# A change to a kernel

A Trainium2 kernel in raw Bass. Each change is traced through the code before it is run; then its result is given, and at the end why.

## The inputs

From the reference program:

~~~python
kernel_name = 'mk_gnn_ffn_d2_gnn_r16_5592f5'
~~~

The reference program's inputs, by name, type and shape:

~~~text
x: float32 [3125, 256]
src: int32 [103125]
dst: int32 [103125]
L0_gnn_W: float32 [4, 64, 256]
L0_gnn_att: float32 [4, 128]
L0_ffn_sW1: float32 [256, 256]
L0_ffn_sb1: float32 [256]
L0_ffn_sW2: float32 [256, 128]
L0_ffn_sb2: float32 [128]
L0_ffn_sW3: float32 [128, 256]
L0_ffn_sb3: float32 [256]
L0_ffn_eW1: float32 [4, 256, 128]
L0_ffn_eb1: float32 [4, 128]
L0_ffn_eW2: float32 [4, 128, 64]
L0_ffn_eb2: float32 [4, 64]
L0_ffn_eW3: float32 [4, 64, 256]
L0_ffn_eb3: float32 [4, 256]
L0_ffn_gW: float32 [256, 4]
L0_ffn_gb: float32 [4]
L1_gnn_W1: float32 [256, 256]
L1_gnn_b1: float32 [256]
L1_gnn_W2: float32 [256, 256]
L1_gnn_b2: float32 [256]
L1_gnn_a: float32 [1]
L1_ffn_attention_mask: float32 [8, 1, 1, 256]
L1_ffn_wr: float32 [256, 1]
L1_ffn_br: float32 [1]
L1_ffn_w1: float32 [256, 1024]
L1_ffn_b1: float32 [1024]
L1_ffn_w2: float32 [1024, 256]
L1_ffn_b2: float32 [256]
~~~

## The kernel

This version passes the check below. Parts that the changes do not touch are left out, as marked.

~~~python
import concourse.bass as bass
from concourse import mybir
from contextlib import ExitStack, contextmanager
import itertools
FP32 = mybir.dt.float32
BF16 = mybir.dt.bfloat16
FP32R = mybir.dt.float32r
I32 = mybir.dt.int32
ALU = mybir.AluOpType
ACT = mybir.ActivationFunctionType
AXX = mybir.AxisListType.X
N = 3125
P = 125
T = N // P
U = 5
F = 256
KF = F // 128
# ... lines 18 to 35 left out
QB = U * P
# ... lines 37 to 45 left out
SPLIT = ((0, 112), (112, P))
TOPK = N // 2 - 1
BITS = 4
NQ = 2 ** BITS
NR = 32 // BITS
# ... lines 51 to 56 stand in the diff
def scope(nc, k=None):
    with ExitStack() as ctx:
        own = ExitStack()
        sems = []
        def sb(name, shape, dt):
            return ctx.enter_context(nc.sbuf_tensor(name, shape, dt))
        def pb(name, shape, dt):
            return ctx.enter_context(nc.psum_tensor(name, shape, dt))
        def sem(name):
            sems.append(own.enter_context(nc.semaphore(name)))
            return sems[-1]
        yield sb, pb, sem
# ... lines 69 to 107 left out
def setup_phase(k):
    nc = k.nc
    with scope(nc) as (sb, pb, sem):
# ... lines 111 to 135 left out
def edges_and_projection_phase(k):
    nc = k.nc
    v, a, t_, g = nc.vector, nc.scalar, nc.tensor, nc.gpsimd
# ... lines 139 to 141 left out
    with scope(nc, k) as (sb, pb, sem):
        X = k.X
        zs = k.arena[:, :].bitcast(FP32).rearrange("p (t s) -> p t s", t=T)[:, :, 0:HEADS * D1]
        HT = sb("hT_batch", [128, 2, KF, QB], FP32)
# ... lines 146 to 160 left out
        wide = sb("es_wide", [P, HEADS], FP32)
# ... lines 162 to 203 left out
        pads_set, loaded, consts = sem("pads_set"), sem("loaded"), sem("consts")
# ... lines 205 to 457 left out
                def transposes(i):
                    for b, tiles in enumerate(BANKS):
                        if i:
                            pe.wait_ge(ht_ready, 3 * (i - 1) + b + 1)
                        pe.wait_ge(h_ready, U * i + tiles[-1] + 1)
                        for s, u in enumerate(tiles):
                            for q in range(KF):
                                last = t_.transpose(ps_t[:, b, (s * KF + q) * P:(s * KF + q + 1) * P],
                                                    X[:, i * U + u, q * 128:(q + 1) * 128], k.ident[0:P, 0:P])
                        last.then_inc(t_ready, 1)
# ... lines 468 to 530 left out
def copy_cut_act(a, cut, ps):
    for out, piece in cut_pieces(cut, ps):
        a.activation(out, piece, ACT.Copy)
HB = [(0, 1, 2), (3, 4)]
# ... lines 535 to 541 stand in the diff
def zrows(k):
    return k.arena[:, :].rearrange("p (t h e s) -> p t h e s", t=T, h=HEADS, e=2)
def count_phase(k):
    nc = k.nc
    v, a, t_ = nc.vector, nc.scalar, nc.tensor
    with scope(nc, k) as (sb, pb, sem):
        hots = U * U * 2 * P * 2
# ... lines 549 to 572 stand in the diff
                top_b = k.top[:, :].unsqueeze(1).to_broadcast([P, T, HEADS])
                v.tensor_tensor(out=src_exp[:, :, :, 0], in0=k.es[:, :, :], in1=top_b, op=ALU.subtract)
# ... lines 575 to 578 left out
                v.tensor_scalar(k.dst_exp[:, :, :, 1], u_dst[:, :, :], 0.01, None, ALU.mult)
                v.drain()
                v.tensor_tensor(out=m_dst[:, :, :], in0=u_dst[:, :, :], in1=k.dst_exp[:, :, :, 1], op=ALU.max)
                v.drain()
                v.tensor_tensor(out=k.dst_exp[:, :, :, 0], in0=u_dst[:, :, :], in1=m_dst[:, :, :], op=ALU.subtract)
# ... lines 584 to 616 left out
                with dve.Fori(1, T) as i:
# ... lines 618 to 620 left out
                dve.wait_ge(blk_done, U * T + U)
                for m in range(EARLY):
                    dve.wait_ge(k.mask_done, sum(GROUPS[m]))
                    upper_kinds(k, m)
                    v.drain()
                    lower_kinds(k, m).then_inc(k.kinds_done, GROUPS[m][1])
# ... lines 627 to 633 stand in the diff
                a.activation(src_exp[:, :, :, :], src_exp[:, :, :, :], ACT.Exp)
                a.activation(k.dst_exp[:, :, :, :], k.dst_exp[:, :, :, :], ACT.Exp)
                a.drain().then_inc(exps_done, 1)
                def hist_out(j, w, u):
                    act.wait_ge(hist_done, U * (U * j + w) + u + 1)
                    for b, groups in enumerate(HB):
                        n = len(groups) * G
                        last = a.activation(
# ... lines 642 to 653 stand in the diff
                def second_part(t):
                    act.wait_ge(rest_done, t + 1)
                    a.activation(zpart(t, 1), rest[:, :, :, :], ACT.Copy).then_inc(second_done, 1)
# ... lines 657 to 672 stand in the diff
                    act.wait_ge(blk_stored, 32 * (j + 1))
                    tile(j, 0)
                    with act.Fori(1, U if j < U - 1 else U - EARLY) as w:
                        tile(j, w)
                act.wait_ge(k.ed_first, 32)
                act.wait_ge(blk_stored, 32 * U + 32)
# ... lines 679 to 686 stand in the diff
                    pe.wait_ge(hot_done, U * i + u + 1)
                    pe.wait_ge(blk_done, U * i + u + 1 - BACK[u] + U)
                    for b, groups in enumerate(HB):
                        for s, gg in enumerate(groups):
                            for c in range(2):
                                last = t_.matmul(ps[0:P, PAIR[u], b, s * P:(s + 1) * P],
# ... lines 693 to 736 stand in the diff
                            sp.dma_start(k.counts[:, j * QB:(j + 1) * QB].rearrange("(t p) d -> p t d", p=P)[lo_:hi_],
                                         blk[j % 2][lo_:hi_, :, :]).then_inc(blk_stored, 16)
def more_windows_phase(k, r):
    nc = k.nc
    v, t_, g = nc.vector, nc.tensor, nc.gpsimd
    with scope(nc) as (sb, pb, sem):
# ... lines 743 to 746 left out
        win, rel, rq_i, rq_f = (k.kinds_mem[:, c * 2 * keys:(c + 1) * 2 * keys].bitcast(I32 if c == 2 else FP32).rearrange("p (u w) -> p u w", u=U)
# ... lines 748 to 781 left out
def store_last_block(k, sp):
    for lo_, hi_ in SPLIT:
        sp.dma_start(k.counts[:, (U - 1) * QB:N].rearrange("(t p) d -> p t d", p=P)[lo_:hi_],
                     k.blk[lo_:hi_, :, :]).then_inc(k.blk_stored, 16)
def clear_low_phase(k):
    nc = k.nc
    with scope(nc) as (sb, pb, sem):
        zero = k.kinds_mem[:, 0:N]
        zero_set, cleared = sem("zero_set"), sem("cleared")
        with nc.Block() as block:
# ... lines 792 to 795 left out
            @block.sync
# ... lines 797 to 803 stand in the diff
                with sp.Fori(0, T) as t:
                    sp.dma_start(k.counts_low[bass.ds(t * P, P), :], zero[:, :]).then_inc(cleared, 16)
                sp.wait_ge(cleared, 16 * T)
def more_counts_phase(k):
    nc = k.nc
    v, t_ = nc.vector, nc.tensor
    with scope(nc) as (sb, pb, sem):
        acc = k.kinds_mem[:, 0:2 * N].bitcast(FP32).rearrange("p (t c) -> p t c", t=T)
        high, low = (k.kinds_mem[:, (2 + c) * N:(3 + c) * N].rearrange("p (t c) -> p t c", t=T) for c in range(2))
        hots = U * P * 2
        row_hot, col_hot = (k.kinds_all[:, 4 * N + c * hots:4 * N + (c + 1) * hots].rearrange("p (u r c) -> p u r c", u=U, c=2) for c in range(2))
        ps = pb("m_ps", [128, 2, 512], FP32)
        in_done, hot_done, hist_done, sum_done, stored = sem("m_in"), sem("m_hot"), sem("m_hist"), sem("m_sum"), sem("m_stored")
        def tile(counts, i):
            return counts.rearrange("(t p) d -> p t d", p=P)[:, :, bass.ds(i * P, P)]
        with nc.Block() as block:
            @block.sync
            def _(sp):
                sp.sem_inc(stored, 32)
                with sp.Fori(0, T) as i:
                    sp.wait_ge(stored, 32 * (i + 1))
                    sp.dma_start(high[:, :, :], tile(k.counts, i)).then_inc(in_done, 16)
                    sp.dma_start(low[:, :, :], tile(k.counts_low, i)).then_inc(in_done, 16)
                    sp.wait_ge(sum_done, i + 1)
                    sp.dma_start(tile(k.counts, i), high[:, :, :]).then_inc(stored, 16)
                    sp.dma_start(tile(k.counts_low, i), low[:, :, :]).then_inc(stored, 16)
                sp.wait_ge(stored, 32 * (T + 1))
# ... lines 831 to 854 left out
            def _(pe):
                with pe.Fori(0, T) as i:
                    for u in range(U):
                        pe.wait_ge(hot_done, U * i + u + 1)
                        for b, groups in enumerate(HB):
                            for s, gg in enumerate(groups):
                                for c in range(2):
# ... lines 862 to 868 stand in the diff
        tile = k.kinds_mem[:, 0:N].rearrange("p (t c) -> p t c", t=T)
        tr, absent, junk = (k.kinds_mem[:, c * N:(c + 1) * N] for c in range(1, 4))
# ... lines 871 to 892 stand in the diff
                    pe.wait_ge(tile_in, 16 * (i + 1))
                    for t in range(T):
                        last = t_.matmul(ps[0:P, t // TQ, (t % TQ) * P:(t % TQ + 1) * P], tile[:, t, :], k.ident_bf[0:P, 0:P],
                                         start=True, stop=True)
                    last.then_inc(tr_psum, 1)
            @block.vector
            def _(dve):
                if with_max:
                    dve.wait_ge(es_loaded, 16 * HEADS)
                with dve.Fori(0, T) as i:
                    dve.wait_ge(tr_psum, i + 1)
# ... lines 904 to 918 left out
                    v.nop().then_inc(tr_done, 1)
# ... lines 920 to 923 left out
def gat_attend_phase(k, name, planes):
    nc = k.nc
    v, a, t_ = nc.vector, nc.scalar, nc.tensor
# ... lines 927 to 930 left out
    with scope(nc) as (sb, pb, sem):
        ec = k.es_mask
        has = sb(name + "has_edge", [P, T, HEADS], FP32)
# ... lines 934 to 950 left out
        act_passed = sem(name + "act_passed")
# ... lines 952 to 1107 left out
GROUPS = ((0, 4), (4, 4), (8, 4), (12, 4), (16, 4), (20, 5))
# ... lines 1109 to 1112 left out
    first = 4 * (m % RING)
# ... lines 1114 to 1140 left out
def gat_separable_phase(k):
    nc = k.nc
    v, a, t_ = nc.vector, nc.scalar, nc.tensor
    NM = len(GROUPS)
# ... lines 1145 to 1151 left out
    with scope(nc, k) as (sb, pb, sem):
# ... lines 1153 to 1157 left out
        num, den = k.num, k.den
# ... lines 1159 to 1163 left out
        cnt_in = [sem(f"cnt_in{m}") for m in range(NM)]
        ed_in = [sem(f"ed_in{h}") for h in range(HEADS)]
        mask_done, kinds_done, group_done = k.mask_done, k.kinds_done, sem("group_done")
        bank_done, slope_done, bank_free = sem("bank_done"), sem("slope_done"), sem("bank_free")
        act_passed = sem("act_passed")
        def data(b):
            return (b + U - 1) % U
        with nc.Block() as block:
# ... lines 1172 to 1175 left out
            def _(sp):
                sp.sem_inc(group_done, NM - 1)
                sp.sem_inc(bank_free, 2 * U)
# ... lines 1179 to 1183 left out
                def load_cnt(j, m):
                    t0, n = GROUPS[m]
                    for lo_, hi_ in SPLIT:
                        sp.dma_start(cnt[lo_:hi_, t0:t0 + n, :],
                                     k.counts.rearrange("(t p) d -> p t d", p=P)[lo_:hi_, t0:t0 + n, bass.ds(j * QB, QB)]).then_inc(cnt_in[m], 16)
                sp.wait_ge(mask_done, T)
                sp.wait_ge(k.blk_stored, 32 * U + 32)
                store_last_block(k, sp)
                sp.wait_ge(mask_done, 2 * T)
                for lo_, hi_ in SPLIT:
                    sp.dma_start(k.X[lo_:hi_, :, :], k.x.rearrange("(t p) f -> p t f", p=P)[lo_:hi_]).then_inc(x_in, 16)
                sp.wait_ge(k.blk_stored, 32 * U + 64)
                with sp.Fori(1, U) as b:
                    for h in range(HEADS - 1):
                        sp.wait_ge(mask_done, T * (HEADS * (b - 1) + h + 1))
                        load_ed(b - 1, h)
                    for m in range(NM):
                        if m == NM - 2:
                            sp.wait_ge(mask_done, T * HEADS * b)
                            load_ed(b - 1, HEADS - 1)
                        sp.wait_ge(kinds_done, T * (HEADS * b - 1) + sum(GROUPS[m]))
                        load_cnt(b - 1, m)
            @block.scalar
            def _(act):
                def scaled(b, h, some):
                    q = HEADS * b + h
                    for u in some:
                        pos = ORDER.index(u)
                        act.wait_ge(bank_free, U * q + U + pos + 1)
                        act.sem_inc(act_passed, 1)
                        act.wait_ge(bank_done, U * q + pos + 1)
                        act.sem_inc(act_passed, 1)
                        a.activation(slope[:, u, :], ps[0:P, BANK[h % 2][u], WP:WP + W3], ACT.Copy,
                                     scale=k.dst_exp[:, bass.ds(U * data(b) + u, 1), h, 1:2].rearrange("p a e -> p (a e)")).then_inc(slope_done, 1)
                def masks(b, h, m, part, first):
# ... lines 1219 to 1227 stand in the diff
                    if part[0] == 0 and m == RING - 1:
                        if not (first and h == 0):
                            act.wait_ge(bank_done, U * (HEADS * b + h))
                            act.sem_inc(act_passed, 1)
                    elif part[0] == 0:
                        act.wait_ge(group_done, (NM - 1) * (HEADS * b + h) + (m + RING + 1 if m < RING else m - RING + NM))
                        act.sem_inc(act_passed, 1)
                    for s in range(*part):
                        mask_tile(k, h, t0 + s, slots_of(m)[0] + s).then_inc(mask_done, 1)
                def block_masks(b, first):
                    for h in range(HEADS):
                        before = None if first and h == 0 else (b, h - 1) if h else (b - 1, HEADS - 1)
# ... lines 1240 to 1253 left out
            def _(dve):
                def make_kinds(b, h, m):
# ... lines 1256 to 1259 left out
                    dve.wait_ge(mask_done, T * q + t0 + n)
                    above = upper_kinds(k, m)
                    if m == WHOLE and h in WHOLE_HEADS:
                        above.then_inc(kinds_done, n)
                        return
                    v.drain()
                    lower_kinds(k, m).then_inc(kinds_done, n)
# ... lines 1267 to 1281 left out
                def block_kinds(b, first):
                    for h in range(HEADS):
                        before = None if first and h == 0 else (b, h - 1) if h else (b - 1, HEADS - 1)
# ... lines 1285 to 1345 left out
def moe_phase(k):
    nc = k.nc
    v, a, t_ = nc.vector, nc.scalar, nc.tensor
# ... lines 1349 to 1356 left out
    with scope(nc, k) as (sb, pb, sem):
        H = sb("h_moe", [P, U, F], FP32)
        HT = sb("hT_moe", [128, KF, QB], FP32)
# ... lines 1360 to 1419 left out
        with nc.Block() as block:
            @block.sync
            def _(sp):
# ... lines 1423 to 1438 left out
                    sp.dma_start(b3[r * E1:r * E1 + EX, :], wr["L0_ffn_eb3"]).then_inc(b3_in, 16)
                    sp.dma_start(b3[r * E1 + EX:(r + 1) * E1, :], wr["L0_ffn_sb3"].rearrange("(a f) -> a f", a=1)).then_inc(b3_in, 16)
# ... lines 1441 to 1447 stand in the diff
            @block.gpsimd
            def _(pool):
# ... lines 1450 to 1683 left out
            def _(pe):
                def transposes(i, first):
                    for b, tiles in enumerate(BANKS):
                        if not first and b == 0:
                            pe.wait_ge(share_out, 2 * PAIRS * i)
                        pe.wait_ge(h_ready, U * i + tiles[-1] + 1)
                        for s, u in enumerate(tiles):
                            for q in range(KF):
                                last = t_.transpose(ps_t[:, b, (s * KF + q) * P:(s * KF + q + 1) * P],
                                                    H[:, u, q * 128:(q + 1) * 128], k.ident[0:P, 0:P])
                        last.then_inc(t_ready, 1)
                def layers(i, first=False):
                    def free(m):
# ... lines 1697 to 1813 left out
SURE = TOPK - QB - (TOPK - QB) % P
SURE_T = T - U
NTS = SURE // P
# ... lines 1817 to 1820 left out
    def __init__(self, sb, sem, name, tiles, take, groups, memory=None):
        self.T, self.take, self.NT = tiles, take, groups
# ... lines 1823 to 1851 left out
        self.mask_done, self.mask_psum = sem(name + "mask_done"), sem(name + "mask_psum")
# ... lines 1853 to 1889 left out
def choice_places(dve, v, k, s, pos, ids, memory_free=lambda: None):
# ... lines 1891 to 1893 left out
    v.drain().then_inc(s.mask_done, 1)
# ... lines 1895 to 1930 left out
def choice_masks(pe, t_, k, s):
    pe.wait_ge(s.mask_done, 1)
# ... lines 1933 to 1935 left out
def choice_ids(pe, t_, s):
    for t in range(s.T):
        if t % 2 == 0 and t // 2 in s.parts:
            pe.wait_ge(s.hot_done, s.parts.index(t // 2) + 1)
# ... lines 1940 to 1946 stand in the diff
    NS = U * len(counts)
# ... lines 1948 to 1954 stand in the diff
    Q_LAST = 4 * U - 1
    COUNTS_AT = ((0, 13), (0, 17), (0, 20), (0, 24), (1, 4), (1, 9), (1, 14), (1, 19)) if len(counts) == 1 else ()
# ... lines 1957 to 1962 stand in the diff
        pa, ring, rstd, c_in = k.pa, k.ring, k.rstd, k.c_in
        pb_ = sb(name + "parts_b", [P, T, X2], FP32R)
        ROWS = [pa, pb_, pa, pb_]
        wide = sb(name + "wide", [P, RF, QB], FP32R)
        tmp = sb(name + "tmp", [P, U, F], FP32)
        spare_mem = sb(name + "meansT", [128, U * F], FP32)
        meansT = spare_mem[:, 0:KF * QB].rearrange("p (q c) -> p q c", q=KF)
# ... lines 1970 to 1974 left out
        resid_last = raw
# ... lines 1976 to 1985 stand in the diff
        slope = k.slope
        st = sb(name + "bn_st", [P, U, 6], FP32)
        mv = sb(name + "bn_mv", [P, U, 2], FP32)
        ps = pb(name + "ps", [128, U, 512], FP32)
        ps_w = pb(name + "ps_w", [128, 3, 512], FP32)
        s1.put_sums(ps_w[0:P, 0, 0:NR * NQ], ps_w[0:P, 2, 0:4 * SURE_T], ps_w[0:P, 1, 0:2 * NTS])
        b_in, w_in, next_in = sem(name + "b_in"), sem(name + "w_in"), sem(name + "next_in")
        wide_done, wide_used, sum_done, c_out = (sem(name + "wide_done"), sem(name + "wide_used"), sem(name + "sum_done"),
# ... lines 1994 to 2001 left out
        weights_done, x_stored = sem(name + "weights_done"), sem(name + "x_stored")
# ... lines 2003 to 2021 stand in the diff
                            counts_in(0, 0, s)
                    with sp.Fori(1 if n == 0 else 0, U if n < 3 else U - 2) as i:
                        for s in range(NS):
                            counts_in(n, i, s)
                for i in range(U - 2, U):
                    for part in range(len(LAST)):
                        for s in range(NS):
# ... lines 2029 to 2035 left out
            def _(pool):
# ... lines 2037 to 2057 left out
                for i in range(U - 1):
# ... lines 2059 to 2062 left out
                    pool.dma_start(rows_of_block(k.x_dram, i)[:, :, F:XR], k.stat[:, tiles, :]).then_inc(x_stored, 16)
# ... lines 2064 to 2067 left out
                pool.wait_ge(wide_done, TB * chunk_of(U, 0) + RB * U)
# ... lines 2069 to 2075 left out
            def _(pe):
                def sums_across(n, i, after):
                    rows = ROWS[n]
                    q = U * n + i
                    for s in range(NS):
# ... lines 2081 to 2083 left out
                        for some in turns:
                            for w in range(U):
# ... lines 2086 to 2088 left out
                                for c in some:
                                    c0, c1 = COLS[c]
# ... lines 2091 to 2169 left out
            def _(dve):
# ... lines 2171 to 2301 left out
                for n in range(3):
                    if n == 1:
                        dve.wait_ge(wide_done, TB * U + RB * U)
# ... lines 2305 to 2339 left out
                choice_places(dve, v, k, s1, k.early_pos, k.early_ids, lambda: dve.wait_ge(wide_done, TB * chunk_of(U, 0) + RB * U))
# ... lines 2341 to 2343 left out
            def _(act):
# ... lines 2345 to 2348 left out
                act.sem_inc(wide_done, RB * U)
                act.sem_inc(wide_used, RF)
                def hi(n, i):
                    act.wait_ge(top_done, U * (n + 1) + i + 1)
                    a.activation(ROWS[(n + 1) % 2][:, bass.ds(i * U, U), F:2 * F], tmp[:, :, :], ACT.Copy).then_inc(hi_done, 1)
                def widen(n, i, before):
                    q = U * n + i
                    for s in range(NS):
                        for w in range(U):
                            t = s * U + w
# ... lines 2359 to 2367 stand in the diff
                            else:
                                a.activation(wide[:, t % RF, :], tile, ACT.Copy).then_inc(wide_done, 1)
# ... lines 2370 to 2373 left out
                for n in range(3):
# ... lines 2375 to 2378 left out
                    with act.Fori(1, U) as i:
# ... lines 2380 to 2383 left out
                for i, root_at in ((U - 2, 4 * U), (U - 1, 3 * U)):
                    for part, some in enumerate(LAST):
                        c0, c1 = some[0] * P, (some[-1] + 1) * P
                        chunk = chunk_of(i, part)
                        for t in range(TB):
                            s = t // U
# ... lines 2390 to 2398 stand in the diff
    X, wr = k.X, k.args
    HB8 = HIDDEN // 128
    TAIL = TOPK - (NT - 1) * P
    GROUP = ((0, 3), (3, NTS - 3), (NTS, 3), (NTS + 3, NT - NTS - 3))
# ... lines 2403 to 2406 left out
    last = slice(L * U, T)
# ... lines 2408 to 2410 left out
    def banks(g):
# ... lines 2412 to 2414 left out
    with scope(nc) as (sb, pb, sem):
        H = sb("f_h", [P, NT, F], FP32)
        late = sb("f_rows_in", [P, NT - NTS, XR], FP32)
        HT = sb("f_hT", [128, 2, KF, QB], FP32)
# ... lines 2419 to 2421 left out
        A = sb("f_a", [128, HB8, QB], FP32)
# ... lines 2423 to 2435 left out
        s = Choice(sb, sem, "f_", T, TOPK - SURE, NT - NTS)
# ... lines 2437 to 2452 left out
        with nc.Block() as block:
            @block.sync
            def _(sp):
# ... lines 2456 to 2461 left out
                sp.dma_start(rows_of_block(k.x_dram, L)[:, :, F:XR], k.stat[:, last, :]).then_inc(x_stored, 16)
# ... lines 2463 to 2582 left out
            def _(act):
                a.activation(warm[:, :], k.eps[:, :], ACT.Gelu_apprx_tanh)
                def copies(g):
                    t0, n = GROUP[g]
                    for b, tiles in enumerate(banks(g)):
                        act.wait_ge(t_ready, sum(BANKN[0:g]) + b + 1)
                        for i, u in enumerate(tiles):
                            m = ROWS[t0 + u]
                            done = a.activation(HT[:, g % 2, :, u * P:u * P + m],
# ... lines 2592 to 2606 left out
            def _(pe):
                def transposes(g):
                    t0, n = GROUP[g]
                    for b, tiles in enumerate(banks(g)):
                        if g:
                            pe.wait_ge(ht_ready, sum(BANKN[0:g]))
                        for i, u in enumerate(tiles):
                            c = t0 + u
                            m = ROWS[c]
                            pe.wait_ge(h_ready, c + 1)
                            for q in range(KF):
                                done = t_.transpose(ps_t[:, b, (i * KF + q) * P:(i * KF + q) * P + m],
                                                    H[0:m, c, q * 128:(q + 1) * 128], k.ident[0:m, 0:m])
                        done.then_inc(t_ready, 1)
                def hidden(g, after={}):
                    pe.wait_ge(ht_ready, sum(BANKN[0:g + 1]))
                    n = cols(g)
                    for o in range(HB8):
# ... lines 2625 to 2627 left out
                        for q in range(KF):
                            done = t_.matmul(ps_f[:, m % 2, 0:n], w1[:, q, o * 128:(o + 1) * 128], HT[:, g % 2, q, 0:n],
                                             start=(q == 0), stop=(q == KF - 1))
                        done.then_inc(f_done, 1)
                        if o in after:
                            after[o]()
                def results(g, after={}):
                    t0, n = GROUP[g]
                    pe.wait_ge(f_out, HB8 * (g + 1))
                    for b, tiles in enumerate(banks(g)):
                        if g > 1:
                            pe.wait_ge(o_free, sum(BANKN[0:g - 2]) + min(b + 1, BANKN[g - 2]))
                        for i, u in enumerate(tiles):
                            m = ROWS[t0 + u]
                            for o in range(HB8):
                                done = t_.matmul(ps_o[0:m, g % 2, b, i * F:(i + 1) * F], A[:, o, u * P:u * P + m], w2[:, o, :],
                                                 start=(o == 0), stop=(o == HB8 - 1))
                                if u == tiles[-1] and o == HB8 - 1:
                                    done.then_inc(o_done, 1)
# ... lines 2647 to 2669 left out
def program(nc, **args):
# ... lines 2671 to 2673 left out
    (k.x, k.src, k.dst, k.L0_gnn_W, k.L0_gnn_att) = (args[n] for n in ("x", "src", "dst", "L0_gnn_W", "L0_gnn_att"))
    k.args = args
    k.out = args["out"]
    def dram(name, shape, dt):
        return nc.dram_tensor(name, shape, dt, kind="Internal").ap()
    k.z_dram = dram("z_dram", [T, P, HEADS, D1], FP32)
    k.es_dram = dram("es_dram", [T, HEADS, P], FP32)
    k.ed_dram = dram("ed_dram", [HEADS, T, P], FP32)
# ... lines 2682 to 2695 stand in the diff
        k.iota_row = sb("iota_row", [128, P], BF16)
        k.es = sb("es", [P, T, HEADS], FP32)
# ... lines 2698 to 2708 left out
        k.dst_exp = sb("dst_exp", [P, T, HEADS, 2], FP32)
        k.num_mem = sb("head_sums", [P, HEADS * U * D1], FP32)
        k.num = k.num_mem[:, :].rearrange("p (h u c) -> p h u c", h=HEADS, u=U)
# ... lines 2712 to 2714 left out
        with nc.sbuf_tensor("iota_mem", [128, GROUPS[2][1] * HEADS * WP], BF16) as k.iota_mem, nc.sbuf_tensor("arena", [P, ARENA], BF16) as k.arena:
# ... lines 2716 to 2719 left out
            with nc.sbuf_tensor("ed_rows", [P, HEADS, QB], FP32) as k.ed_b, nc.sbuf_tensor("blk", [P, T * QB + 1], BF16) as blk_mem, \
                    nc.sbuf_tensor("kinds_mem", [128, T * QB + 2 * N + 1], BF16) as k.kinds_all:
                k.kinds_mem = k.kinds_all[0:P]
                k.blk = blk_mem[:, 0:T * QB].rearrange("p (t d) -> p t d", t=T)
                count_phase(k)
                with nc.If_cmp(rounds.val, 2, "IS_GE"):
                    enter_branch(nc)
                    clear_past_phase(k)
                    clear_low_phase(k)
# ... lines 2729 to 2736 stand in the diff
                with nc.Else():
                    enter_branch(nc)
# ... lines 2739 to 2746 stand in the diff
        k.ffn_w1 = sb("ffn_w1", [128, KF, HIDDEN], FP32)
        k.ffn_b1 = sb("ffn_b1", [128, HIDDEN // 128], FP32)
        k.eps = sb("x_eps", [P, 1], FP32)
        k.slope = sb("x_slope", [P, 1], FP32)
# ... lines 2751 to 2758 stand in the diff
        k.wr_b = sb("router_w", [P, F], FP32)
        k.br_b = sb("router_b", [P, 1], FP32)
# ... lines 2761 to 2767 left out
        k.above_i = sb("above_i", [P, NQ - 1], I32)
# ... lines 2769 to 2778 stand in the diff
_INS = ['x', 'src', 'dst', 'L0_gnn_W', 'L0_gnn_att', 'L0_ffn_sW1', 'L0_ffn_sb1', 'L0_ffn_sW2', 'L0_ffn_sb2', 'L0_ffn_sW3',
        'L0_ffn_sb3', 'L0_ffn_eW1', 'L0_ffn_eb1', 'L0_ffn_eW2', 'L0_ffn_eb2', 'L0_ffn_eW3', 'L0_ffn_eb3', 'L0_ffn_gW',
# ... lines 2781 to 2797 left out
~~~

## The check

Each version is built for the chip and then run in the instruction-level simulator with its race detector on. The run must end, and the outputs must be finite and agree with the reference within bounds. A version can fail by a data race, a semaphore race, a deadlock, NaN or inf, wrong values, a read of memory that it has not written, or a refusal by the build. The simulator fills memory that was never written with NaN and refuses most reads of bytes that still belong to an earlier tile.

## Change 1, to the kernel above

~~~diff
--- before.py
+++ after.py
@@ -51,6 +51,9 @@
 XR = F + 4
 RB = 3
 CSPLIT = ((0, 112), (112, P))
+RP = 640
+CUT = 384
+PAD_ROWS = RP - QB + 1
 class Env:
     pass
 @contextmanager
@@ -535,7 +538,6 @@
 PAIR = [0, 1, 2, 0, 1]
 BACK = [2, 2, 5, 3, 3]
 TQ = 4
-TR_AFTER = [(0, 1), (2,), (3, 4), (5,), (6,)]
 NTB = (T + TQ - 1) // TQ
 def zparts(k):
     return zrows(k)[:, :, :, :, 0:W3].rearrange("p t h e (c d) -> p t h e c d", c=3)
@@ -549,24 +551,25 @@
         hot = k.x_mem[:, :, :].rearrange("p t f -> p (t f)").bitcast(BF16)[:, 0:hots].rearrange("p (u g e r c) -> p u g e r c", u=U, g=U, e=2, c=2)
         row_hot, col_hot = hot[:, :, :, 0, :, :], hot[:, :, :, 1, :, :]
         blk = [k.blk, k.kinds_mem[:, 0:T * QB].rearrange("p (t d) -> p t d", t=T)]
-        tr = k.kinds_mem[:, T * QB:T * QB + 2 * N].rearrange("p (a s) -> p a s", a=2)
         u_dst = sb("u_dst", [P, T, HEADS], FP32)
         m_dst = sb("m_dst", [P, T, HEADS], FP32)
         src_exp = sb("src_exp", [P, T, HEADS, 2], FP32)
         zs = k.arena[:, :].bitcast(FP32).rearrange("p (t s) -> p t s", t=T)[:, :, 0:HEADS * D1]
         full, rest = (k.num_mem[:, c * HEADS * 2 * D1:(c + 1) * HEADS * 2 * D1].rearrange("p (h e d) -> p h e d", h=HEADS, e=2) for c in range(2))
         ps = pb("ps_hist", [128, 3, 2, 512], FP32)
-        ps_tr = pb("ps_tr", [128, 2, 512], FP32)
         hot_done, hist_done, blk_done = sem("hot_done"), sem("hist_done"), sem("blk_done")
-        tr_psum, tr_done = sem("tr_psum"), sem("tr_done")
-        blk_stored, tr_stored = k.blk_stored, k.tr_stored
+        blk_stored = k.blk_stored
         terms_done, exps_done = sem("terms_done"), sem("exps_done")
         scaled, first_done, rest_done, second_done = sem("z_scaled"), sem("z_first"), sem("z_rest_done"), sem("z_second")
         def zpart(t, c):
             return zparts(k)[:, bass.ds(t, 1), :, :, c, :].rearrange("p a h e d -> p (a h) e d")
+        pad = k.kinds_mem[0:PAD_ROWS, T * QB:T * QB + N]
+        pad_set = sem("pad_set")
         with nc.Block() as block:
             @block.gpsimd
             def _(pool):
+                nc.gpsimd.memset(pad, 0.0)
+                nc.gpsimd.drain().then_inc(pad_set, 1)
                 clear_past(k, pool)
             @block.vector
             def _(dve):
@@ -627,7 +630,6 @@
                 v.drain()
             @block.scalar
             def _(act):
-                act.sem_inc(tr_done, 2)
                 act.sem_inc(blk_done, U)
                 act.sem_inc(first_done, 1)
                 act.wait_ge(terms_done, 1)
@@ -642,12 +644,6 @@
                             blk[j % 2][:, :, bass.ds(w * P + u * G * U + groups[0] * G, n)],
                             ps[0:P, PAIR[u], b, 0:n * T].rearrange("p (d t) -> p t d", t=T), ACT.Copy)
                     last.then_inc(blk_done, 1)
-                def tr_out(i, banks):
-                    for r in banks:
-                        n = min(TQ, T - r * TQ)
-                        act.wait_ge(tr_psum, NTB * i + r + 1)
-                        a.activation(tr[:, bass.ds(i % 2, 1), r * TQ * P:(r * TQ + n) * P].rearrange("p a c -> p (a c)"),
-                                     ps_tr[0:P, r % 2, 0:n * P], ACT.Copy).then_inc(tr_done, 1)
                 def first_part(t):
                     act.wait_ge(scaled, t + 1)
                     a.activation(zpart(t, 0), full[:, :, :, :], ACT.Copy).then_inc(first_done, 1)
@@ -657,16 +653,12 @@
                 def tile(j, w, early=None):
                     i = U * j + w
                     first = j == 0 and isinstance(w, int)
-                    if not first:
-                        act.wait_ge(tr_stored, 32 * i)
                     for u in range(U):
                         hist_out(j, w, u)
                         if u == 0 and not first:
                             second_part(i - 1)
                         if u == 1:
                             first_part(i)
-                        if not first:
-                            tr_out(i - 1, TR_AFTER[u])
                         if early is not None and u < GROUPS[early][1]:
                             mask_tile(k, 0, GROUPS[early][0] + u, slots_of(early)[0] + u).then_inc(k.mask_done, 1)
                 for j in range(U):
@@ -679,8 +671,6 @@
                 for m in range(EARLY):
                     tile(U - 1, U - EARLY + m, m)
                 second_part(T - 1)
-                act.wait_ge(tr_stored, 32 * T)
-                tr_out(T - 1, range(NTB))
             @block.tensor
             def _(pe):
                 def histogram(i, u):
@@ -693,44 +683,23 @@
                                                  col_hot[:, u, gg, :, c], row_hot[:, u, gg, :, c],
                                                  start=(c == 0), stop=(c == 1))
                     last.then_inc(hist_done, 1)
-                def transposes(j, w, banks):
-                    for r in banks:
-                        pe.wait_ge(tr_done, NTB * (U * j + w) + r + 1 + (1 if r == 0 else 0))
-                        for s in range(min(TQ, T - r * TQ)):
-                            last = t_.matmul(ps_tr[0:P, r % 2, s * P:(s + 1) * P],
-                                             blk[j % 2][:, r * TQ + s, bass.ds(w * P, P)],
-                                             k.ident_bf[0:P, 0:P], start=True, stop=True)
-                        last.then_inc(tr_psum, 1)
-                def tile(j, w, before):
-                    i = U * j + w
+                for u in range(U):
+                    histogram(0, u)
+                with pe.Fori(1, T) as i:
                     for u in range(U):
                         histogram(i, u)
-                        if before:
-                            if u == 0:
-                                pe.wait_ge(blk_done, U * i + U)
-                            transposes(*before, TR_AFTER[u])
-                for j in range(U):
-                    tile(j, 0, (j - 1, U - 1) if j else None)
-                    with pe.Fori(1, U) as w:
-                        tile(j, w, (j, w - 1))
-                pe.wait_ge(blk_done, U * T + U)
-                transposes(U - 1, U - 1, range(NTB))
             @block.sync
             def _(sp):
                 sp.sem_inc(blk_stored, 64)
-                sp.sem_inc(tr_stored, 64)
                 for lo_, hi_ in SPLIT:
                     sp.dma_start(k.ed_b[lo_:hi_, :, :],
                                  k.ed_dram[:, (U - 1) * U:T, :].rearrange("h t p -> h (t p)").unsqueeze(0).to_broadcast([hi_ - lo_, HEADS, QB]))\
                         .then_inc(k.ed_first, 16)
+                sp.wait_ge(pad_set, 1)
+                for plane in (k.counts_wide, k.counts_low_wide):
+                    sp.dma_start(plane[N:N + PAD_ROWS, :], pad).then_inc(k.pad_stored, 16)
                 for j in range(U):
-                    with sp.Fori(0, U) as w:
-                        i = j * U + w
-                        sp.wait_ge(tr_done, NTB * (i + 1) + 2)
-                        sp.wait_ge(tr_stored, 32 * i + 64)
-                        for lo_, hi_ in SPLIT:
-                            sp.dma_start(k.countsT.rearrange("(t p) s -> t p s", p=P)[bass.ds(i, 1), lo_:hi_, :].rearrange("a p s -> (a p) s"),
-                                         tr[lo_:hi_, bass.ds(i % 2, 1), :].rearrange("p a s -> p (a s)")).then_inc(tr_stored, 16)
+                    sp.wait_ge(blk_done, U * U * (j + 1) + U)
                     if j < U - 1:
                         sp.wait_ge(blk_stored, 32 * j + 64)
                         for lo_, hi_ in SPLIT:
@@ -797,7 +766,6 @@
             def _(sp):
                 sp.wait_ge(k.ed_first, 32)
                 sp.wait_ge(k.blk_stored, 32 * U + 32)
-                sp.wait_ge(k.tr_stored, 32 * T + 64)
                 store_last_block(k, sp)
                 sp.wait_ge(k.blk_stored, 32 * U + 64)
                 sp.wait_ge(zero_set, 1)
@@ -862,7 +830,7 @@
                                     last = t_.matmul(ps[0:P, b, s * P:(s + 1) * P], col_hot[:, gg, :, c], row_hot[:, gg, :, c],
                                                      start=(c == 0), stop=(c == 1))
                         last.then_inc(hist_done, 1)
-def transpose_counts_phase(k, name, counts, countsT, with_max, plane):
+def transposed_sums_phase(k, name, counts, with_max, plane):
     nc = k.nc
     v, t_ = nc.vector, nc.tensor
     with scope(nc) as (sb, pb, sem):
@@ -871,22 +839,20 @@
         mx1 = sb(name + "mx1", [P, HEADS], FP32)
         ps = pb(name + "ps", [128, NTB, 512], FP32)
         es_row = k.arena[0:P, 0:2 * HEADS * N].bitcast(FP32).rearrange("p (h n) -> p h n", h=HEADS)
-        tile_in, tr_psum, tr_done, stored = sem(name + "tile_in"), sem(name + "psum"), sem(name + "done"), sem(name + "stored")
+        tile_in, tr_psum, tr_done = sem(name + "tile_in"), sem(name + "psum"), sem(name + "done")
         es_loaded = sem(name + "es_loaded")
         with nc.Block() as block:
             @block.sync
             def _(sp):
-                sp.sem_inc(stored, 16)
+                sp.sem_inc(tr_done, 1)
                 if with_max:
                     for h in range(HEADS):
                         sp.dma_start(es_row[:, h, :].rearrange("q (t p) -> q t p", p=P),
                                      k.es_dram[:, h, :].unsqueeze(0).to_broadcast([P, T, P])).then_inc(es_loaded, 16)
                 with sp.Fori(0, T) as i:
-                    sp.wait_ge(stored, 16 * (i + 1))
+                    sp.wait_ge(tr_done, i + 1)
                     sp.dma_start(tile[:, :, :], counts.rearrange("(t p) d -> p t d", p=P)[:, :, bass.ds(i * P, P)]).then_inc(tile_in, 16)
-                    sp.wait_ge(tr_done, i + 1)
-                    sp.dma_start(countsT[bass.ds(i * P, P), :], tr[:, :]).then_inc(stored, 16)
-                sp.wait_ge(stored, 16 * (T + 1))
+                sp.wait_ge(tr_done, T + 1)
             @block.tensor
             def _(pe):
                 with pe.Fori(0, T) as i:
@@ -1219,9 +1185,6 @@
                     t0, n = GROUPS[m]
                     if first and h == 0 and m < EARLY:
                         return
-                    if first and h == 0 and m == NM - 1:
-                        act.wait_ge(k.tr_stored, 32 * T + 64)
-                        act.sem_inc(act_passed, 1)
                     if m == 0 and part[0] == 0 and not first:
                         act.wait_ge(ed_in[h], 32 * b)
                         act.sem_inc(act_passed, 1)
@@ -1441,7 +1404,7 @@
                 for s in range(RB):
                     src = k.counts[s * QB:(s + 1) * QB, 0:QB].rearrange("(t p) d -> p t d", p=P)
                     for lo_, hi_ in CSPLIT:
-                        sp.dma_start(k.ring[lo_:hi_, s, :, :], src[lo_:hi_]).then_inc(k.c_in[s], 16)
+                        sp.dma_start(k.ring[lo_:hi_, s, :, 0:QB], src[lo_:hi_]).then_inc(k.c_in[s], 16)
                 sp.wait_ge(cleared, 1)
                 for e in range(EX):
                     sp.dma_start(w2p[:, e, (e % 2) * H2:(e % 2 + 1) * H2], wr["L0_ffn_eW2"][e]).then_inc(w_in, 16)
@@ -1940,7 +1903,7 @@
         last = t_.matmul(s.ps_ids, s.hot_lo[:, t // 2, :, t % 2], s.ids2[:, t, :, :].rearrange("p e c -> p (e c)"),
                          start=(t == 0), stop=(t == s.T - 1))
     last.then_inc(s.ids_psum, 1)
-def convolutions_phase(k, name, counts, countsT, later):
+def convolutions_phase(k, name, counts, wide_counts, later):
     nc = k.nc
     v, a, t_ = nc.vector, nc.scalar, nc.tensor
     X = k.X
@@ -1948,7 +1911,6 @@
     TB = NS * U
     NB = 4 * U
     RF = 5
-    STEPS = [counts, countsT, counts, countsT]
     LAST = ((0, 1, 2), (3, 4)) if len(counts) == 1 else (tuple(range(U)),)
     COLS = ((0, 3 * P + 1), (3 * P, QB))
     TAKE = ((0, 3 * P), (3 * P, QB))
@@ -1957,6 +1919,9 @@
     MASKS_AT = (1, 22) if len(counts) == 1 else None
     def chunk_of(i, part):
         return Q_LAST - 1 + (i - U + 2) * len(LAST) + part
+    def loaded(n, chunk, s):
+        before = U * len(counts) * (32 * ((n + 1) // 2) + 16 * U * (n // 2))
+        return before + (16 * U if n % 2 else 32) * (len(counts) * (chunk - U * n) + s // U + 1)
     def sums_before(i):
         return (U - 1) * (Q_LAST - 1) + (i - U + 2) * (U - len(LAST))
     with scope(nc, later) as (sb, pb, sem):
@@ -1976,10 +1941,9 @@
         s1 = Choice(sb, sem, name + "c_", SURE_T, SURE, NTS, k.hots_mem)
         eps = k.eps
         tab_i = sb(name + "tab_i", [P, T + NQ], I32)
-        num = sb(name + "num", [P, T], FP32)
-        one = sb(name + "one", [P, T], FP32)
-        inv = sb(name + "inv", [P, 2, T], FP32)
-        degree = sb(name + "degree", [P, T], FP32)
+        free = k.dst_exp[:, :, :, :].rearrange("p t h e -> p (t h e)")
+        num, one, degree = (free[:, c * T:(c + 1) * T] for c in range(3))
+        inv = free[:, 3 * T:5 * T].rearrange("p (j t) -> p j t", j=2)
         row_sums = sb(name + "row_sums", [P, U, NS, U], FP32)
         W = sb(name + "w", [128, 2, KF, F], FP32)
         bias = sb(name + "bias", [P, 2, F], FP32)
@@ -2003,19 +1967,29 @@
         with nc.Block() as block:
             @block.sync
             def _(sp):
+                def transposed_in(s, slot, row, n_rows, at):
+                    plane = wide_counts[s // U]
+                    for w in range(U):
+                        t = (s % U) * U + w
+                        first = plane[row, t * P:(t + 1) * P]
+                        sp.dma_start_transpose(ring[:, slot, w, at:at + n_rows],
+                                               bass.AP(first.tensor, first.offset, [[N, n_rows], [1, 128]])).then_inc(c_in[s % U], 16)
                 def counts_in(n, i, s):
-                    src = STEPS[n][s // U][(s % U) * QB:(s % U + 1) * QB, bass.ds(i * QB, QB)].rearrange("(t p) d -> p t d", p=P)
                     slot = bass.ds((i * NS + (NS * U * n + s)) % RB, 1)
                     sp.wait_ge(wide_done, U * (NS * (U * n + i) + s) + U)
-                    for lo_, hi_ in CSPLIT:
-                        sp.dma_start(ring[lo_:hi_, slot, :, :].rearrange("p a t d -> p (a t) d"), src[lo_:hi_]).then_inc(c_in[s % U], 16)
+                    if n % 2:
+                        transposed_in(s, slot, bass.ds(i * QB, RP), RP, 0)
+                    else:
+                        src = counts[s // U][(s % U) * QB:(s % U + 1) * QB, bass.ds(i * QB, QB)].rearrange("(t p) d -> p t d", p=P)
+                        for lo_, hi_ in CSPLIT:
+                            sp.dma_start(ring[lo_:hi_, slot, :, 0:QB].rearrange("p a t d -> p (a t) d"), src[lo_:hi_]).then_inc(c_in[s % U], 16)
                 def last_counts_in(i, part, s):
                     c0, c1 = LAST[part][0] * P, (LAST[part][-1] + 1) * P
-                    src = STEPS[3][s // U][(s % U) * QB:(s % U + 1) * QB, i * QB + c0:i * QB + c1].rearrange("(t p) d -> p t d", p=P)
+                    at = CUT if c0 else 0
+                    n_rows = (CUT if c1 < QB else RP) - at
                     chunk = NS * chunk_of(i, part) + s
                     sp.wait_ge(wide_done, U * chunk + U)
-                    for lo_, hi_ in CSPLIT:
-                        sp.dma_start(ring[lo_:hi_, chunk % RB, :, c0:c1], src[lo_:hi_]).then_inc(c_in[s % U], 16)
+                    transposed_in(s, slice(chunk % RB, chunk % RB + 1), slice(i * QB + c0, i * QB + c0 + n_rows), n_rows, at)
                 for n in range(4):
                     if n == 0:
                         for s in range(RB, NS):
@@ -2359,9 +2333,9 @@
                             if t in before:
                                 before[t]()
                             if w == 0:
-                                act.wait_ge(c_in[s % U], 32 * (len(counts) * q + s // U + 1))
+                                act.wait_ge(c_in[s % U], loaded(n, q, s))
                             act.wait_ge(wide_used, TB * q + t + 1)
-                            tile = ring[:, bass.ds((i * NS + (NS * U * n + s)) % RB, 1), w, :].rearrange("p a d -> p (a d)")
+                            tile = ring[0:P, bass.ds((i * NS + (NS * U * n + s)) % RB, 1), w, 0:QB].rearrange("p a d -> p (a d)")
                             if n == 0:
                                 a.activation(wide[:, t % RF, :], tile, ACT.Copy,
                                              accum_out=row_sums[:, bass.ds(i, 1), s, w:w + 1].rearrange("p a c -> p (a c)")).then_inc(wide_done, 1)
@@ -2390,9 +2364,10 @@
                             if part == 0 and t == root_at:
                                 roots(i - 1)
                             if t % U == 0:
-                                act.wait_ge(c_in[s % U], 32 * (len(counts) * chunk + s // U + 1))
+                                act.wait_ge(c_in[s % U], loaded(3, chunk, s))
                             act.wait_ge(wide_used, TB * chunk + t + 1)
-                            a.activation(wide[:, t % RF, c0:c1], ring[:, (NS * chunk + s) % RB, t % U, c0:c1], ACT.Copy).then_inc(wide_done, 1)
+                            at = CUT if c0 else 0
+                            a.activation(wide[:, t % RF, c0:c1], ring[0:P, (NS * chunk + s) % RB, t % U, at:at + c1 - c0], ACT.Copy).then_inc(wide_done, 1)
 def ffn_phase(k):
     nc = k.nc
     v, a, t_ = nc.vector, nc.scalar, nc.tensor
@@ -2682,14 +2657,13 @@
     k.key_win = dram("key_win", [SROWS, WIN], FP32)
     k.rows_dram = dram("rows_dram", [2, HEADS, T, P], FP32)
     k.x_dram = dram("x_dram", [N, XR], FP32)
-    k.counts = dram("counts", [N, N], BF16)
-    k.countsT = dram("countsT", [N, N], BF16)
-    k.counts_low = dram("counts_low", [N, N], BF16)
-    k.countsT_low = dram("countsT_low", [N, N], BF16)
+    k.counts_wide = dram("counts", [N + PAD_ROWS, N], BF16)
+    k.counts_low_wide = dram("counts_low", [N + PAD_ROWS, N], BF16)
+    k.counts, k.counts_low = k.counts_wide[0:N, :], k.counts_low_wide[0:N, :]
     with scope(nc) as (sb, pb, sem):
         k.win_in, k.more_in = sem("win_in"), sem("more_in")
-        k.blk_stored, k.ed_first = sem("blk_stored"), sem("ed_first")
-        k.tr_stored, k.mask_done, k.kinds_done = sem("tr_stored"), sem("mask_done"), sem("kinds_done")
+        k.blk_stored, k.ed_first, k.pad_stored = sem("blk_stored"), sem("ed_first"), sem("pad_stored")
+        k.mask_done, k.kinds_done = sem("mask_done"), sem("kinds_done")
         k.ident = sb("ident", [128, 128], FP32)
         k.ident_bf = sb("ident_bf", [128, 128], BF16)
         k.ones = sb("ones", [128, 128], FP32)
@@ -2729,8 +2703,8 @@
                     with nc.Fori(1, rounds) as r:
                         more_windows_phase(k, r)
                         more_counts_phase(k)
-                    transpose_counts_phase(k, "th_", k.counts, k.countsT, True, 0)
-                    transpose_counts_phase(k, "tl_", k.counts_low, k.countsT_low, False, 1)
+                    transposed_sums_phase(k, "th_", k.counts, True, 0)
+                    transposed_sums_phase(k, "tl_", k.counts_low, False, 1)
                     k.acc = blk_mem[:, :].bitcast(FP32)[:, 0:HEADS * T * D1].rearrange("p (h t c) -> p h t c", h=HEADS, t=T)
                     gat_attend_phase(k, "two_", [k.counts, k.counts_low])
                     gat_finish_phase(k)
@@ -2739,8 +2713,8 @@
                     gat_separable_phase(k)
                 nc.end_all_ifs()
         k.pa = sb("parts_a", [P, T, X2], FP32R)
-        k.ring_mem = sb("ring", [P, RB * U * QB + 1], BF16)
-        k.ring = k.ring_mem[:, 0:RB * U * QB].rearrange("p (a t d) -> p a t d", a=RB, t=U)
+        k.ring_mem = sb("ring", [128, RB * U * RP], BF16)
+        k.ring = k.ring_mem[:, :].rearrange("p (a t d) -> p a t d", a=RB, t=U)
         k.rstd = sb("conv_rstd", [P, T], FP32)
         k.c_in = [sem(f"c_in{s}") for s in range(U)]
         moe_phase(k)
@@ -2751,8 +2725,8 @@
         k.last_rows = k.cut_mem[0:P, :].bitcast(FP32).rearrange("p (u f) -> p u f", u=U)
         k.early_pos = sb("early_pos", [P, SURE_T], FP32)
         k.early_ids = sb("early_ids", [P, NTS], I32)
-        k.early_rows = k.ring_mem[:, 0:2 * NTS * XR].bitcast(FP32).rearrange("p (c f) -> p c f", f=XR)
-        k.hots_mem = k.ring_mem[:, 2 * NTS * XR:RB * U * QB]
+        k.early_rows = k.ring_mem[0:P, 0:2 * NTS * XR].bitcast(FP32).rearrange("p (c f) -> p c f", f=XR)
+        k.hots_mem = k.ring_mem[0:P, 2 * NTS * XR:RB * U * QB]
         k.early_in = sem("early_in")
         k.stat = sb("x_stat", [P, T, 4], FP32)
         k.dot = sb("x_dot", [P, T], FP32)
@@ -2769,10 +2743,10 @@
         with nc.If_cmp(rounds.val, 2, "IS_GE"):
             enter_branch(nc)
             clear_past_phase(k)
-            convolutions_phase(k, "two", [k.counts, k.counts_low], [k.countsT, k.countsT_low], None)
+            convolutions_phase(k, "two", [k.counts, k.counts_low], [k.counts_wide, k.counts_low_wide], None)
         with nc.Else():
             enter_branch(nc)
-            convolutions_phase(k, "one", [k.counts], [k.countsT], k)
+            convolutions_phase(k, "one", [k.counts], [k.counts_wide], k)
         nc.end_all_ifs()
         ffn_phase(k)
         k.past.close()
~~~

### Trace

1. The hunks, in order.
 - Constants: RP=640, CUT=384, PAD_ROWS=640-625+1=16. TR_AFTER is removed.
 - `count_phase`: `tr`, `ps_tr`, `tr_psum`, `tr_done` and `tr_stored` go. `pad` = `kinds_mem[0:16, 15625:18750]` and `pad_set` arrive, with a Pool memset.
 - ACT: the preset, `tr_out` and the `tr_stored` waits go.
 - PE: the transposes go, leaving histograms only.
 - SP: the countsT stores go. Two pad stores with `k.pad_stored` and a `blk_done` wait come in.
 - `clear_low_phase`: a `tr_stored` wait goes.
 - `transposed_sums_phase`: the countsT store and `stored` go, and `tr_done` is preset to 1.
 - `gat_separable_phase`: the ACT wait on `tr_stored` before mask group NM-1 goes.
 - `moe_phase`: ring loads use columns 0:QB.
 - `convolutions_phase`: `loaded`, `transposed_in`, small tiles inside `k.dst_exp`, new ring slices.
 - `program`: DRAM planes of 3141 rows, ring [128, 9600], `pad_stored` replaces `tr_stored`, new call arguments.

2. Histogram pacing. Is `blk` still protected? `blk_done` starts at U=5, and each tile adds 5. SP waits `U * U * (j + 1) + U`: 30 for j=0, 80 for j=2, 130 for j=4, exactly all tiles of block j. ACT waits `blk_stored` at 32(j+1); for j=2 this is 96 = preset 64 plus block 0's store. PE was also a reader of `blk`, but that reader is gone. `histogram(0,u)` then `Fori(1, T)` covers 25 tiles. This place holds.

3. Pad contents. `nc.gpsimd.memset(pad, 0.0)` is followed by `drain().then_inc(pad_set, 1)`, and SP waits `pad_set` 1 before reading. Pool writes SBUF, which is legal. Partitions 0..15 and 3125 columns match `plane[N:N + PAD_ROWS, :]`. `blk[1]` ends at element 15625, so there is no overlap. The producer side is ordered.

4. Source bounds of the transposes. For i=4, rows are 2500..3139. For t=24, 128 columns from 3000 run 3 past the row, so the last row 3139 reaches three elements of row 3140. The plane has rows 0..3140, all written once the pad stores land. For part 1 of i=4, rows are 2875..3130. In bounds.

5. Destination and values. Slot stride is 3200 elements = 6400 B, w stride 1280 B, CUT 768 B, all multiples of 32. Row counts 640, 384 and 256 are multiples of 16, bf16, into SBUF, issued from SP: the constraints for a DMA transpose on the Trainium skill's DMA page. `ring[p,w,c]` = `counts[i*QB+c, t*P+p]`, the old countsT element. Part 1 starts at source row i*QB+375 and lands at 384; ACT reads 384:634 into `c0:c1` = 375:625. Partitions 125..127 are never read, since readers take `ring[0:P]`. Values agree.

6. `c_in` counts. Even step: 2 loads of 16 = 32; odd: 5 transposes = 80. `loaded` for one plane: before is 0, 160, 560, 720 at n=0..3. Actual: 5*32=160, +5*80=560, +160=720. For n=3, chunk 18: 720+80*(3+1)=1040, the fourth load of step 3. Chunk 21: 720+560=1280, after 3+4=7 loads: right. Two planes double everything, with `s // U` picking the second. Each load on one `c_in[s]` follows the consumer of the previous one through `wide_done` with depth 3, so increments of two chunks do not mix. Transposes are all on SP, so a second transposing stream does not appear.

7. `transposed_sums_phase`. Preset 1; SP waits `tr_done` i+1: i=0 passes, i=12 needs 12 tiles finished, i=24 needs 24. PE read the tile before the vector step finished it, so the reload is ordered. The final wait is T+1=26 = 1+25. Closed as far as printed.

8. Reused `k.dst_exp`. Five slices of T=25 fp32 need 125 elements, and the tile has 25*HEADS*2; the HEADS line is left out. The old readers are in the attention phases before. Space: ring grows from 18752 to 19200 B per partition, and 500 B of small tiles leave `convolutions_phase`; the `moe_phase` total cannot be formed.

9. Who waits for the pad stores? The added lines are `sp.dma_start(plane[N:N + PAD_ROWS, :], pad).then_inc(k.pad_stored, 16)`, twice, giving 32. `pad_stored` is a new name, declared in `program`; unmarked omitted lines predate it, so no omitted line can wait on it. Searching every added line finds the declaration and the increment and no `wait_ge(k.pad_stored, ...)`. Could another wait cover it? `blk_stored` and `ed_first` count other DMAs. The Trainium skill's DMA page says completion is not FIFO per issuing engine, and that two DMAs through one queue are not ordered; only the DMA's own full semaphore says it landed. A Block end is not printed as waiting for DMAs, and the old code carried `tr_stored` waits across phases for just that.

10. First conflicting accesses. The old ACT line `act.wait_ge(k.tr_stored, 32 * T + 64)` stood before mask group NM-1 in the first pass, the group whose lower kinds first go into the memory that held `tr`, elements 15625 to 21875. `pad` takes the first half of that memory, and its reader is an in-flight DMA. The wait was removed with nothing put in its place. The `slots_of` lines are partly left out, so exact bytes cannot be shown, yet the old wait marks the overlap. Later `kinds_all` is released and its bytes reused by later tensors, likewise without a pad wait.

11. Second conflict, in DRAM, shown entirely by printed lines. In `convolutions_phase` step n=1 at i=4, `transposed_in` reads rows 3125..3139 and a little of 3140 of the `counts` plane. Those bytes are written only by the pad store. SP waits `wide_done` and nothing that follows from `pad_stored`. Write and read are therefore unordered, though far apart in time.

12. Weighing. Pacing, transposed geometry and `loaded` close. The pad stores have no waiter on any path: their SBUF source is overwritten and their DRAM result read without an order. A detector working on ordering flags this on every schedule; in plain time the values would probably be right. The forecast is a data race, reached first at the write over `pad` or at latest at the pad-row read.

Verdict before the run: it fails with a data race (chance of passing: 23 in 100).

### Result

The version passed the check.

## Why change 1 passed

A near version produced NaN or inf:

~~~text
NonfiniteError: counts has 1920 nan elements, 2.34375%
~~~

From that version to this one:

~~~diff
--- before.py
+++ after.py
@@ -54,6 +54,5 @@
 RP = 640
 CUT = 384
-COUNT_ROWS = (U - 1) * QB + RP
-COUNT_PITCH = 3136
+PAD_ROWS = RP - QB + 1
 class Env:
     pass
@@ -565,7 +564,11 @@
         def zpart(t, c):
             return zparts(k)[:, bass.ds(t, 1), :, :, c, :].rearrange("p a h e d -> p (a h) e d")
+        pad = k.kinds_mem[0:PAD_ROWS, T * QB:T * QB + N]
+        pad_set = sem("pad_set")
         with nc.Block() as block:
             @block.gpsimd
             def _(pool):
+                nc.gpsimd.memset(pad, 0.0)
+                nc.gpsimd.drain().then_inc(pad_set, 1)
                 clear_past(k, pool)
             @block.vector
@@ -693,4 +696,7 @@
                                  k.ed_dram[:, (U - 1) * U:T, :].rearrange("h t p -> h (t p)").unsqueeze(0).to_broadcast([hi_ - lo_, HEADS, QB]))\
                         .then_inc(k.ed_first, 16)
+                sp.wait_ge(pad_set, 1)
+                for plane in (k.counts_wide, k.counts_low_wide):
+                    sp.dma_start(plane[N:N + PAD_ROWS, :], pad).then_inc(k.pad_stored, 16)
                 for j in range(U):
                     sp.wait_ge(blk_done, U * U * (j + 1) + U)
@@ -1966,6 +1972,7 @@
                     for w in range(U):
                         t = (s % U) * U + w
+                        first = plane[row, t * P:(t + 1) * P]
                         sp.dma_start_transpose(ring[:, slot, w, at:at + n_rows],
-                                               plane[row, t * P:t * P + 128]).then_inc(c_in[s % U], 16)
+                                               bass.AP(first.tensor, first.offset, [[N, n_rows], [1, 128]])).then_inc(c_in[s % U], 16)
                 def counts_in(n, i, s):
                     slot = bass.ds((i * NS + (NS * U * n + s)) % RB, 1)
@@ -2651,10 +2658,10 @@
     k.rows_dram = dram("rows_dram", [2, HEADS, T, P], FP32)
     k.x_dram = dram("x_dram", [N, XR], FP32)
-    k.counts_wide = dram("counts", [COUNT_ROWS, COUNT_PITCH], BF16)
-    k.counts_low_wide = dram("counts_low", [COUNT_ROWS, COUNT_PITCH], BF16)
-    k.counts, k.counts_low = k.counts_wide[0:N, 0:N], k.counts_low_wide[0:N, 0:N]
+    k.counts_wide = dram("counts", [N + PAD_ROWS, N], BF16)
+    k.counts_low_wide = dram("counts_low", [N + PAD_ROWS, N], BF16)
+    k.counts, k.counts_low = k.counts_wide[0:N, :], k.counts_low_wide[0:N, :]
     with scope(nc) as (sb, pb, sem):
         k.win_in, k.more_in = sem("win_in"), sem("more_in")
-        k.blk_stored, k.ed_first = sem("blk_stored"), sem("ed_first")
+        k.blk_stored, k.ed_first, k.pad_stored = sem("blk_stored"), sem("ed_first"), sem("pad_stored")
         k.mask_done, k.kinds_done = sem("mask_done"), sem("kinds_done")
         k.ident = sb("ident", [128, 128], FP32)
~~~

The riskiest read is the transpose of `t` = 24: it takes 128 columns from column 3000, three past the 3125 that exist. `bass.AP(first.tensor, first.offset, [[N, n_rows], [1, 128]])` over planes of pitch `N` turns those three into the next row's first elements, which are written. The pad stores fill rows 3125 to 3140, so the last block's rows (to 3139) and the spill into row 3140 are written too. The surplus lands in partitions 125 to 127 and columns from 625, or, where the last chunks are cut, in columns 375 to 383 and from 634, which ACT never reads.

The near version had `COUNT_PITCH` 3136. 1920 elements at 2.34375% means 81920 = 640 × 128, one transpose, and 1920 = 640 × 3: columns 3125 to 3127, never written. This is the first `t` = 24 read at step 1. Its unwritten rows from 3125 would come at i = 4 (not run).

The pad stores have no wait of their own. By the Trainium skill's DMA page, a semaphore increment lands only after every earlier write of that SDMA engine, and a 112-partition store uses all 16. `act.wait_ge(blk_stored, 32 * U + 32)`, 192 = 64 + 4 × 32, stands before the early masks and so covers the pads. That the race detector counts this order is likely; no message says so.

On a chip. No chip run of this version is shown, and a pass in the simulator leaves that open.

The trace in hindsight. Step 9 went wrong, and steps 10 to 12 rest on it. It said that "`blk_stored` and `ed_first` count other DMAs" and took the page's "completion is not FIFO" as final. The page's example is a later DMA on one engine after an earlier one on 16. Here the later store is `blk[j % 2][lo_:hi_, :, :]` with 112 partitions, all 16 engines, issued on SP after the pads. Its complete increments follow the pad writes on each engine. The printed wait for 192 in ACT, and the same wait in `clear_low_phase`, were there to be tested.

Step 10 treated the removed `tr_stored` wait as the only guard of that memory. Step 11 called the write and the pad-row read unordered, although that read comes after the same waits. Step 9 is right that nothing waits on `k.pad_stored`. Step 4 closed the bounds correctly, but did not mark the three-column spill as the central risk. The counts of steps 2 and 6 hold.

To carry over. When an added DMA has no wait on its own semaphore, check whether a later, waited DMA from the same queue increments on every SDMA engine the first one used; when a transpose is widened to 128 columns, check who writes the extra columns and rows.
